# A change to a kernel

A Trainium2 kernel in raw Bass. Each change is traced through the code before it is run; then its result is given, and at the end why.

## The inputs

The reference program's inputs, by name, type and shape:

~~~text
x: float32 [3125, 64]
src: int32 [53125]
dst: int32 [53125]
edge_attr_8: float32 [53125, 8]
L0_gnn_Wq: float32 [64, 64]
L0_gnn_bq: float32 [64]
L0_gnn_Wk: float32 [64, 64]
L0_gnn_bk: float32 [64]
L0_gnn_Wv: float32 [64, 64]
L0_gnn_bv: float32 [64]
L0_gnn_Wo: float32 [64, 64]
L0_gnn_bo: float32 [64]
L1_gnn_W_P_w: float32 [64, 128]
L1_gnn_W_P_b: float32 [128]
L1_gnn_W_pos: float32 [1, 128]
L1_gnn_qT: float32 [2, 128, 128]
L1_gnn_kT: float32 [2, 128, 128]
L1_gnn_vT: float32 [2, 128, 128]
L1_gnn_ln_scale: float32 [2, 128]
L1_gnn_ln_bias: float32 [2, 128]
L1_gnn_inv_w: float32 [128, 64]
L1_gnn_inv_b: float32 [64]
~~~

## The kernel

This version passes the check below. Parts that the changes do not touch are left out, as marked.

~~~python
from contextlib import ExitStack
import concourse.bass as bass
from concourse import mybir
P = 128
N = 3125
E = 53125
D0, H0 = 64, 8
DM, H1 = 128, 4
LAYERS = 2
EP, ET = 125, 425
EG = 5
NEG = ET // EG
# ... lines 13 to 15 left out
TG = 4
SLOTS = 4
T = 448
# ... lines 19 to 21 left out
WP = [2 + H0, 2]
# ... lines 23 to 26 left out
assert EP * ET == E and T * P >= N + E and T % (TG * SLOTS) == 0 and NEG % 2 == 1
def build(nc, x, src, dst, edge_attr, wq, bq, wk, bk, wv, bv, wo, bo, wp, wpb, wpos, qT, kT, vT,
          ln_scale, ln_bias, inv_w, inv_b, out):
    f32, i32, f16 = mybir.dt.float32, mybir.dt.int32, mybir.dt.float16
# ... lines 31 to 33 left out
    ds = bass.ds
    ctx = ExitStack()
    with ctx:
        def sb(name, shape, dt=f32):
            return ctx.enter_context(nc.sbuf_tensor(name, shape, dt))
        def dram(name, shape, dt=f32):
            return nc.dram_tensor(name, shape, dt, kind="Internal").ap()
        def sem(name):
            return ctx.enter_context(nc.semaphore(name))
        sorted_d = [dram(f"sorted{k}_d", [P * T, WP[k]]) for k in range(2)]
        npos_d = [dram(f"npos{k}_d", [HI * P]) for k in range(2)]
        base_d = [dram(f"base{k}_d", [T]) for k in range(2)]
        basei_d = [dram(f"basei{k}_d", [T], i32) for k in range(2)]
        kv0_d = dram("kv0_d", [NPAD, 2 * D0])
        q0_d = dram("q0_d", [NWIN, D0])
        kv1_d = [dram(f"kv1_{l}_d", [NPAD, 2 * DM]) for l in range(LAYERS)]
        q1_d = [dram(f"q1_{l}_d", [NWIN, DM]) for l in range(LAYERS)]
        edge_d = [dram(f"edge{n}_d", [T * H0]) for n in range(3)]
        carry_d = [dram(f"carry{n}_d", [T * H0]) for n in range(2)]
        ident = sb("ident", [P, P])
        ident16 = sb("ident16", [P, P], f16)
        diff = sb("diff", [P, P])
        below = sb("below", [P, P])
        above = sb("above", [P, P])
        iota = sb("iota", [P, P])
        iota16 = sb("iota16", [P, P], f16)
# ... lines 60 to 65 stand in the diff
            for n in shape:
                size *= n
            ap = arena[:, start:start + size]
            if len(shape) == 2:
                ap = ap.rearrange("p (a b) -> p a b", a=shape[0])
            return ap
        sort_at = [ET * H0 + T * WP[0] + 2 * N + 2 * T * WP[1] + 11 * ET + 2 * T]
        def sort_part(rows, *shape, dt=f32):
            size = 1
            for n in shape:
                size *= n
            words = size if dt in (f32, i32) else -(-size // 2)
            ap = arena[0:rows, sort_at[0]:sort_at[0] + words]
            sort_at[0] += words + words % 2
            if dt is not f32:
                ap = ap.bitcast(dt)[:, 0:size]
            if len(shape) == 2:
                ap = ap.rearrange("p (a b) -> p a b", a=shape[0])
            if len(shape) == 3:
                ap = ap.rearrange("p (a b c) -> p a b c", a=shape[0], b=shape[1])
            return ap
        attr = arena[0:EP, 0:ET * H0].rearrange("p (t h) -> p t h", h=H0)
        empty = part(ET * H0, T, WP[0])
        npos_bc = part(ET * H0 + T * WP[0], N)
        o = ET * H0 + T * WP[0] + 2 * N + T * WP[1]
        ends_i = part(o, 2, ET).bitcast(i32)[0:EP]
        ends = part(o + 2 * ET, 2, ET)[0:EP]
        digit_i = part(o + 4 * ET, ET).bitcast(i32)[0:EP]
        key1 = [part(o + (5 + k) * ET, ET)[0:EP] for k in range(2)]
# ... lines 95 to 101 stand in the diff
        B16 = [sort_part(EP, 2, EG, P, dt=f16) for _ in range(2)]
        AT = [sort_part(HI, 2, EG, EP) for _ in range(2)]
        diag = [sort_part(EP, EG, EP, dt=f16) for _ in range(2)]
        zeros16 = sort_part(EP, P, dt=f16)
        nodes = sort_part(HI, P)
        Hs = [sort_part(HI, 2, P) for _ in range(2)]
        scr = [sort_part(P, 2, 2, P) for _ in range(2)]
        rank = [sort_part(EP, 2, EG) for _ in range(2)]
        first = [sort_part(EP, 2, EG) for _ in range(2)]
# ... lines 111 to 118 stand in the diff
        npos = [sb(f"npos{k}", [HI, P])[:, :] for k in range(2)]
        seed = [sb(f"seed{k}", [HI, P])[:, :] for k in range(2)]
        offs = [sb(f"offs{k}", [HI, 1])[:, :] for k in range(2)]
# ... lines 122 to 130 stand in the diff
        s_const = sem("s_const")
        s_mask = sem("s_mask")
        s_ends = sem("s_ends")
        s_attr = sem("s_attr")
        s_v = sem("s_v")
        s_key = sem("s_key")
        s_oh = sems("s_oh")
        s_ohu = sems("s_ohu")
        s_scan = sems("s_scan")
        s_offs = sems("s_offs")
# ... lines 141 to 146 left out
        s_basel = sems("s_basel")
# ... lines 148 to 152 left out
        s_look = sems("s_look")
        s_first = sems("s_first")
        s_h = sems("s_h")
        s_hs = sems("s_hs")
        s_pl = sems("s_pl")
        s_dig = sems("s_dig")
        s_row = sems("s_row")
        s_pay = sems("s_pay")
        s_sc = [[sem(f"s_sc{k}{n}") for n in range(2)] for k in range(2)]
        s_pat = sem("s_pat")
# ... lines 163 to 168 stand in the diff
            vcount[0] += 1
            ins.then_inc(s_v, 1)
            nc.vector.wait_ge(s_v, vcount[0])
        def since(eng, semaphore, value):
            if not isinstance(value, int) or value > 0:
                eng.wait_ge(semaphore, value)
        def in_pairs(eng, body):
            for b in range(2):
                body(b, 0, b, False)
            with eng.Fori(1, NEG // 2) as i:
                for b in range(2):
                    body(i * 2 + b, i, b, False)
            body(NEG - 1, NEG // 2, 0, True)
        iota_g = iota16[:, :].unsqueeze(1).to_broadcast([P, EG, P])
        H = [banks[k][0:HI, 0:P] for k in range(2)]
        KEYS = [[banks[2 + n][0:EP, k * P:k * P + EP] for n in range(2)] for k in range(2)]
        LOOK = [[banks[4 + n][0:EP, k * P:(k + 1) * P] for n in range(2)] for k in range(2)]
        OFFS = [banks[6 + k][0:HI, 0:1] for k in range(2)]
        ATP = [banks[6 + k][:, :].bitcast(f16)[0:HI, 0:EG * P].rearrange("p (j e) -> p j e", j=EG)
               for k in range(2)]
        BOTH = range(2)
        def sort_sync(sp):
            sp.wait_ge(s_pat, 1)
            for k in BOTH:
                sp.dma_start(sorted_d[k].rearrange("(p t) w -> p t w", p=P),
                             (empty, empty2)[k]).then_inc(s_fill, 16)
            for k in BOTH:
                sp.wait_ge(s_npos[k], 1)
                sp.dma_start(npos_d[k].rearrange("(h l) -> h l", h=HI), npos[k]).then_inc(s_nposd[k], 16)
            for k in BOTH:
                sp.wait_ge(s_nposd[k], 16)
                if k:
                    sp.wait_ge(s_base[0], 1)
                sp.dma_start(npos_bc[0:T // 4, :],
                             npos_d[k][0:N].partition_broadcast(T // 4)).then_inc(s_nposb[k], 16)
            for k in BOTH:
                sp.wait_ge(s_base[k], 1)
                sp.dma_start(base_d[k].rearrange("(p g) -> p g", g=4), basec[k]).then_inc(s_based[k], 16)
# ... lines 207 to 220 stand in the diff
                                    khi[k][:, cols].unsqueeze(2).to_broadcast([EP, EG, HI]), ALU.is_equal)
            nc.vector.tensor_tensor(B16[k][:, b, :, :], iota_g[0:EP, :, :],
                                    klo[k][:, cols].unsqueeze(2).to_broadcast([EP, EG, P]),
                                    ALU.is_equal).then_inc(s_oh[k], 1)
        def sort_vector(dve):
            for k in BOTH:
                key = 1 - k
                vstep(nc.vector.tensor_scalar(digit_i, ends_i[:, key, :], 7, None, ALU.logical_shift_right))
                vstep(nc.vector.tensor_copy(khi[k], digit_i))
                vstep(nc.vector.tensor_scalar(digit_i, ends_i[:, key, :], P - 1, None, ALU.bitwise_and))
                vstep(nc.vector.tensor_copy(klo[k], digit_i))
                nc.vector.tensor_scalar(key1[k], ends[:, key, :], 1.0, None, ALU.add)
                nc.vector.tensor_scalar(keyc[k], ends[:, key, :], -2048.0, None, ALU.add).then_inc(s_key, 1)
            dve.wait_ge(s_key, 2)
            def pass1(g, i, b, last):
                for k in BOTH:
                    since(dve, s_ohu[k], g - 1)
                    onehots(k, g, b)
            in_pairs(dve, pass1)
            for k in BOTH:
                dve.wait_ge(s_ohu[k], NEG)
                vstep(nc.vector.tensor_tensor(cnt[k], H[k], nullm[:, :], ALU.add))
                nc.vector.tensor_tensor_scan(incl[k], ones[0:HI, :], cnt[k], 0.0, ALU.mult,
                                             ALU.add).then_inc(s_scan[k], 1)
            for k in BOTH:
# ... lines 246 to 248 left out
                nc.vector.scalar_tensor_tensor(npos[k], incl[k], offs[k], cnt[k], ALU.add,
                                               ALU.subtract).then_inc(s_npos[k], 1)
                dve.wait_ge(s_npos[k], 1)
                nc.vector.tensor_scalar(seed[k], npos[k], 1.0, None, ALU.add).then_inc(s_seed[k], 1)
            for k in BOTH:
                onehots(k, 0, 0)
            def bases(k):
                dve.wait_ge(s_nposb[k], 16)
                for g in range(4):
                    vstep(nc.vector.tensor_scalar(npos_le[0:T // 4, :], npos_bc[0:T // 4, :],
                                                  thr[:, g:g + 1], 0.0, ALU.is_le, ALU.add,
                                                  accum_out=basec[k][:, g:g + 1]))
                vstep(nc.vector.tensor_scalar(basec[k], basec[k], -1.0, None, ALU.add))
                nc.vector.tensor_copy(basei[k], basec[k]).then_inc(s_base[k], 1)
            def tiles(g, i, b, last):
                for j in range(EG):
                    c = g * EG + j
                    n = (b + j) % 2
                    for k in BOTH:
                        if not last and j == (0, 2)[k]:
                            dve.wait_ge(s_h[k], g * EG + 1)
                            onehots(k, g + 1, 1 - b)
                    for k in BOTH:
                        since(dve, s_first[k], c - 1)
                        dve.wait_ge(s_bc[k], c + 1)
                    for k in BOTH:
                        nc.vector.scalar_tensor_tensor(
                            scr[k][0:EP, n, 0, 0:EP], KEYS[k][n], keyc[k][:, ds(c, 1)],
                            below[0:EP, 0:EP], ALU.is_equal, ALU.mult,
                            accum_out=rank[k][:, b, j:j + 1]).then_inc(s_rank[k], 1)
                    for k in BOTH:
                        dve.wait_ge(s_look[k], c + 1)
                    for k in BOTH:
                        nc.vector.scalar_tensor_tensor(
                            scr[k][0:EP, n, 1, :], LOOK[k][n], 1.0, B16[k][:, b, j, :],
                            ALU.mult, ALU.mult, accum_out=first[k][:, b, j:j + 1]).then_inc(s_first[k], 1)
                for k in BOTH:
                    dve.wait_ge(s_first[k], g * EG + EG)
                    nc.vector.tensor_tensor(place[k][:, b, :], rank[k][:, b, :], first[k][:, b, :],
                                            ALU.add).then_inc(s_pl[k], 1)
                for k in BOTH:
                    dve.wait_ge(s_pl[k], g + 1)
                    nc.vector.tensor_scalar(phi[k][:, b, :], place[k][:, b, :], 7, None,
                                            ALU.logical_shift_right)
                    nc.vector.tensor_scalar(plo[k][:, b, :], place[k][:, b, :], P - 1, None,
# ... lines 294 to 312 stand in the diff
                nc.tensor.matmul(H[k], zeros16[:, 0:HI], zeros16[:, :], start=True, stop=True,
                                 skip_group_check=True)
            def count(k, b, j):
                return nc.tensor.matmul(H[k], A16[k][:, b, j, :], B16[k][:, b, j, :], start=False,
                                        stop=True, skip_group_check=True)
            def hist(g, i, b, last):
                for k in BOTH:
                    pe.wait_ge(s_oh[k], g + 1)
                    for j in range(EG):
                        done = count(k, b, j)
                    done.then_inc(s_ohu[k], 1)
            in_pairs(pe, hist)
            for k in BOTH:
# ... lines 326 to 328 left out
            for k in BOTH:
# ... lines 330 to 332 left out
            def transposes(k, g, b):
                pe.wait_ge(s_oh[k], g + (NEG + 1))
                since(pe, s_ats[k], g)
                for j in range(EG):
                    done = nc.tensor.transpose(ATP[k][:, j, 0:EP], A16[k][:, b, j, :], ident16[0:EP, 0:EP])
                done.then_inc(s_at[k], 1)
            def tiles(g, i, b, last):
                for k in BOTH:
                    pe.wait_ge(s_ats[k], g + 1)
                for j in range(EG):
                    c = g * EG + j
                    for k in BOTH:
                        pe.wait_ge(s_hs[k], c + 1)
                        count(k, b, j).then_inc(s_h[k], 1)
                    n = (b + j) % 2
                    for k in BOTH:
                        pe.wait_ge(s_diag[k], c + 1)
                        for kk in BOTH:
                            since(pe, s_rank[kk], c - 1)
                        nc.tensor.matmul(KEYS[k][n], ones16[0:EP, 0:EP], diag[k][:, j, :],
                                         start=True, stop=True).then_inc(s_bc[k], 1)
                    for k in BOTH:
                        for kk in BOTH:
                            since(pe, s_first[kk], c - 1)
                        nc.tensor.matmul(LOOK[k][n], AT[k][:, b, j, :], Hs[k][:, n, :],
                                         start=True, stop=True).then_inc(s_look[k], 1)
                    if not last and j == 3:
                        for k in BOTH:
                            transposes(k, g + 1, 1 - b)
            for k in BOTH:
                transposes(k, 0, 0)
            in_pairs(pe, tiles)
        def sort_scalar(act):
            act.wait_ge(s_ends, 32)
            act.wait_ge(s_attr, 16)
            act.wait_ge(s_key, 2)
            def diagonal(k, g, j):
                nc.scalar.activation(diag[k][:, j, :], ident16[0:EP, 0:EP], ACT.Copy,
                                     scale=keyc[k][:, ds(g * EG + j, 1)]).then_inc(s_diag[k], 1)
            def transposed(k, g, b):
                act.wait_ge(s_at[k], g + 1)
                nc.scalar.copy(AT[k][:, b, :, :], ATP[k][:, :, 0:EP]).then_inc(s_ats[k], 1)
            def table(k, n, slot):
                act.wait_ge(s_h[k], n)
# ... lines 377 to 389 stand in the diff
                        table(k, c + 2, (b + j + 1) % 2)
                        if not last:
                            act.wait_ge(s_bc[k], c + 1)
                            diagonal(k, g + 1, j)
                    if not last and j == 3:
                        for k in BOTH:
                            transposed(k, g + 1, 1 - b)
            for k in BOTH:
                for j in range(EG):
                    diagonal(k, 0, j)
# ... lines 400 to 417 stand in the diff
        def gstep(ins):
            gcount[0] += 1
            ins.then_inc(s_g, 1)
            nc.gpsimd.wait_ge(s_g, gcount[0])
        def constants_gpsimd(gp):
            kw = dict(allow_small_or_imprecise_dtypes=True)
            nc.gpsimd.iota(diff[:, :], [[1, P]], base=0, channel_multiplier=-1, **kw)
            nc.gpsimd.iota(iota[:, :], [[1, P]], base=0, channel_multiplier=0, **kw)
            nc.gpsimd.iota(iota16[:, :], [[1, P]], base=0, channel_multiplier=0, **kw)
            nc.gpsimd.iota(nodes[:, :], [[1, P]], base=0, channel_multiplier=P, **kw)
# ... lines 428 to 431 left out
        def constants_vector(dve):
# ... lines 433 to 439 left out
            nc.vector.tensor_scalar(nullm[:, :], nodes[:, :], float(N), None, ALU.is_lt)
# ... lines 441 to 443 left out
            vstep(nc.vector.tensor_copy(ends[:, :, :], ends_i[:, :, :]))
        def loads_sync(sp):
            sp.dma_start(ends_i[:, 0, :], src.rearrange("(p t) -> p t", p=EP)).then_inc(s_ends, 16)
            sp.dma_start(ends_i[:, 1, :], dst.rearrange("(p t) -> p t", p=EP)).then_inc(s_ends, 16)
            sp.dma_start(attr, edge_attr.rearrange("(p t) h -> p t h", p=EP)).then_inc(s_attr, 16)
        stage0 = part(0, NB + 1, 3 * D0)
        values = part(0, T, D0)
        stage1 = part(0, NB + 1, 3 * DM)
        acc1 = part((NB + 1) * 3 * DM, 2, NWIN)
        odd1 = part(0, 2, NWIN)
        o = (NB + 1) * 3 * DM + 2 * NWIN
        emb = part(o, NWIN)
        cent = part(o + NWIN, NWIN)
        work1 = part(o + 2 * NWIN, NWIN)
        hT = cent[0:D0 + 1, :]
        den0 = work1[0:D0, :]
        hs = part(o - NWIN, NB, D0)
        sq = part(o - 2 * NWIN, NB, D0)
# ... lines 462 to 466 left out
        Wp = sb("Wp", [D0, DM])
        shift = sb("shift", [P, 2])
        W1 = sb("W1", [P, LAYERS, 3, DM])
# ... lines 470 to 475 left out
        idxs = sb("idxs", [P, SLOTS, TG], i32)
        kv = sb("kv", [P, SLOTS, TG, 2 * DM])
        acc0 = kv[:, :, :, :].rearrange("p a b c -> p (a b c)")[:, 0:NWIN]
        scratch = sb("scratch", [P, SLOTS * TG * DM + 2 * TG * P + 2 * TG * DM])
        qw = scratch[:, 0:SLOTS * TG * DM].rearrange("p (s j c) -> p s j c", s=SLOTS, j=TG)
        o = SLOTS * TG * DM
        RT = scratch[:, o:o + 2 * TG * P].rearrange("p (s c) -> p s c", s=2)
        prods = scratch[:, o + 2 * TG * P:]
        prod = prods.rearrange("p (s j c) -> p s j c", s=2, j=TG)
        odd0 = scratch[:, 0:NWIN]
        chain = scratch[0:H0, 0:5 * T].rearrange("p (n t) -> p n t", n=5)
        R = sb("R", [P, SLOTS, TG, P])
# ... lines 488 to 494 stand in the diff
        fwd = prods[:, 0:EH * P]
        bwd = vw[:, :, :, :].rearrange("p a b c -> p (a b c)")[:, 0:EH * P]
        gate = R[:, :, :, :].rearrange("p a b c -> p (a b c)")[:, 0:EH * P]
        gate2 = R[:, :, :, :].rearrange("p a b c -> p (a b c)")[:, EH * P:2 * EH * P]
        ends_f = sb("ends_f", [P, 3, EB])
        carries = sb("carries", [P, 2, EB])
        s_x = sem("s_x")
        s_w = sem("s_w")
        s_zero = sem("s_zero")
# ... lines 504 to 556 left out
        def fours(eng, stages):
# ... lines 558 to 563 left out
            lead = min(0, min(lag for lag, _ in stages))
# ... lines 565 to 571 left out
            for n in range((TI - 1) * SLOTS, NG + max(lag for lag, _ in stages)):
                step(n // SLOTS, n % SLOTS)
        def load_weights(sp):
# ... lines 575 to 593 left out
            w(invb[:, :], inv_b.partition_broadcast(P))
        wcount = [0]
        def zeros_gpsimd(gp):
            nc.gpsimd.memset(xs[:, NB - 1:NB, :], 0.0).then_inc(s_zero, 1)
            nc.gpsimd.memset(avg[:, :], 1.0 / DM)
# ... lines 599 to 607 left out
        def norm_vector(dve, n):
            if n == 0:
                hT_borders()
            vstep(nc.vector.tensor_reduce(mean[:, :], xs[:, :, :], AX.X, ALU.add))
            vstep(nc.vector.tensor_scalar(mean[:, :], mean[:, :], 1.0 / D0, None, ALU.mult))
            vstep(nc.vector.tensor_tensor(hs[:, :, :], xs[:, :, :],
                                          mean[:, :].unsqueeze(2).to_broadcast([P, NB, D0]), ALU.subtract))
            vstep(nc.vector.tensor_tensor(sq[:, :, :], hs[:, :, :], hs[:, :, :], ALU.mult))
            vstep(nc.vector.tensor_reduce(var[:, :], sq[:, :, :], AX.X, ALU.add))
            nc.vector.tensor_scalar(var[:, :], var[:, :], 1.0 / D0, 1e-5, ALU.mult, ALU.add).then_inc(s_var, 1)
            dve.wait_ge(s_std, n + 1)
            vstep(nc.vector.reciprocal(var[:, :], var[:, :]))
            vstep(nc.vector.tensor_tensor(hs[:, :, :], hs[:, :, :],
                                          var[:, :].unsqueeze(2).to_broadcast([P, NB, D0]), ALU.mult))
            nc.vector.tensor_scalar(hs[:, :, :], hs[:, :, :], 0.0, None, ALU.max).then_inc(s_hn, 1)
        TR = -(-NB // 4)
        def norm_scalar(act, n):
            act.wait_ge(s_var, n + 1)
            nc.scalar.activation(var[:, :], var[:, :], ACT.Sqrt).then_inc(s_std, 1)
            for g in range(TR):
                blocks = min(4, NB - g * 4)
                act.wait_ge(s_tp, n * TR + g + 1)
                nc.scalar.copy(hT[0:D0, g * 512:g * 512 + blocks * P],
# ... lines 631 to 640 left out
        def project_tensor(pe, n, lhs, rhs, cols):
            for b in range(NT):
                m = n * NT + b
                since(pe, s_pjs, m - 3)
                nc.tensor.matmul(banks[b % 4][:, 0:cols], lhs[:, b * P:(b + 1) * P], rhs, start=True,
                                 stop=True).then_inc(s_pj, 1)
        def project_scalar(act, n, stage, cols):
            for b in range(NT):
                act.wait_ge(s_pj, n * NT + b + 1)
                nc.scalar.copy(stage[:, b, :], banks[b % 4][:, 0:cols]).then_inc(s_pjs, 1)
# ... lines 651 to 655 left out
        def windows_sync(sp, n, k, q_d, width):
            sp.wait_ge(s_tab, 32 * (n + 1))
            sp.wait_ge(s_basel[k], 32)
            def load(i, s, g):
                since(sp, s_qe, g + (n * NG - SLOTS + 1))
                _, bases = nc.values_load_multi_w_load_instructions(
                    base_i[k][0:1, ds(g * TG, TG)], min_val=0, max_val=N - 1, engines=[mybir.EngineType.SP])
                for j in range(TG):
                    sp.dma_start(qw[:, s, j, 0:width], q_d[ds(bases[j], P), :]).then_inc(s_qw[s], 16)
            fours(sp, [(0, load)])
        def gather_gpsimd(gp, n, kv_d, width):
            gp.wait_ge(s_tab, 32 * (n + 1))
            def gather(i, s, g):
                gp.wait_ge(s_ix, g + (n * NG + 1))
                since(gp, s_prod, g + (n * NG - SLOTS + 1))
                since(gp, s_vw if n else s_vc, g + (n * NG - SLOTS + 1))
                gp.sem_inc(s_turn, 1)
                for j in range(TG):
                    gp.indirect_dma_start(
                        out=kv[:, s, j, 0:2 * width], out_offset=None, in_=kv_d,
                        in_offset=bass.IndirectOffsetOnAxis(ap=idxs[:, s, j:j + 1], axis=0)
                    ).then_inc(s_kv[s], 16)
            fours(gp, [(0, gather)])
        def rows(n, i):
            return i * (16 * TG) + (n * TI + 1) * 16 * TG
        def stage_indices(act, n, k):
            def fn(i, s, g):
                since(act, s_kv[s], rows(n, i) - 16 * TG)
                nc.scalar.copy(idxs[:, s, :], idx[k][:, ds(g * TG, TG)]).then_inc(s_ix, 1)
            return fn
        def copy_transposed(act, n):
            def fn(i, s, g):
                act.wait_ge(s_rt, g + (n * NG + 1))
                since(act, s_qe, g + (n * NG - 1))
                nc.scalar.copy(RT[:, s % 2, :], banks[s % 2][:, :]).then_inc(s_rts, 1)
            return fn
        def keep_values(act):
            def fn(i, s, g):
                act.wait_ge(s_kv[s], rows(0, i))
                nc.scalar.copy(values[:, ds(g * TG, TG), :], kv[:, s, :, 0:2 * D0][:, :, D0:2 * D0]
                               ).then_inc(s_vc, 1)
            return fn
        def one_hot(dve, n, k, ring):
            def fn(i, s, g):
                ring(i, s, g)
                nc.vector.tensor_tensor(R[:, s, :, :], iota[:, :].unsqueeze(1).to_broadcast([P, TG, P]),
                                        seg[k][:, ds(g * TG, TG)].unsqueeze(2).to_broadcast([P, TG, P]),
                                        ALU.is_equal).then_inc(s_R, 1)
            return fn
        def one_hot_scalar(act, nR, k, ring):
            def distance(i, s, g):
                ring(i, s, g)
                for j in range(TG):
                    done = nc.scalar.activation(R[:, s, j, :], iota[:, :], ACT.Abs, scale=-1.0,
                                                bias=seg[k][:, ds(g * TG + j, 1)])
# ... lines 711 to 716 left out
        def transposes(pe, n, nR):
            def fn(i, s, g):
                pe.wait_ge(s_R, g + (nR * NG + 1))
                since(pe, s_rts, g + (n * NG - 1))
# ... lines 721 to 724 left out
        def expand(pe, n, width):
            def fn(i, s, g):
                pe.wait_ge(s_rts, g + (n * NG + 1))
                pe.wait_ge(s_qw[s], rows(n, i))
                since(pe, s_prod, g + (n * NG - 1))
# ... lines 730 to 735 left out
        def logits(dve, n, width, heads):
            def times(i, s, g):
                dve.wait_ge(s_kv[s], rows(n, i))
                dve.wait_ge(s_qe, g + (n * NG + 1))
                since(dve, s_red, g + (n * NG - 1))
# ... lines 741 to 743 left out
            def total(i, s, g):
                dve.wait_ge(s_prod, g + (n * NG + 1))
                since(dve, s_lg, g + (n * NG - 1))
                nc.vector.tensor_reduce(red[:, s % 2, 0:TG * heads].rearrange("p (j h) -> p j h", j=TG),
                                        prod[:, s % 2, :, 0:width].rearrange("p j (h d) -> p j h d", h=heads),
                                        AX.X, ALU.add).then_inc(s_red, 1)
            return times, total
        def a_vector(dve):
            times, total = logits(dve, 0, D0, H0)
            def bias(i, s, g):
                dve.wait_ge(s_red, g + 1)
                at = S[0][:, ds(g * TG, TG), 2:2 + H0]
                nc.vector.scalar_tensor_tensor(
                    at, red[:, s % 2, :].rearrange("p (j h) -> p j h", j=TG), (D0 // H0) ** -0.5, at,
                    ALU.mult, ALU.add).then_inc(s_lg, 1)
            def ring(i, s, g):
                since(dve, s_rt, g - SLOTS + 1)
            fours(dve, [(0, one_hot(dve, 0, 0, ring)), (1, times), (1, total), (1, bias)])
        def max_tensor(pe):
            pe.wait_ge(s_lg, NG)
            for g in range(EB // 4):
                pe.wait_ge(s_ls, g + 1)
                since(pe, s_lts, g - 3)
# ... lines 767 to 771 left out
            for g in range(EB // 4):
                since(pe, s_sh, g - 3)
# ... lines 774 to 778 left out
        def max_scalar(act):
            act.wait_ge(s_lg, NG)
            act.wait_ge(s_qe, NG)
            for g in range(EB // 4):
                t = g * 4 * (P // H0)
                since(act, s_lt, g - 1)
                nc.scalar.copy(RT[:, g % 2, :].rearrange("p (t h) -> p t h", h=H0),
                               S[0][:, t:t + 4 * (P // H0), 2:2 + H0]).then_inc(s_ls, 1)
                act.wait_ge(s_lt, g + 1)
                nc.scalar.copy(LT[:, g * 512:(g + 1) * 512], banks[4 + g % 4][:, :]).then_inc(s_lts, 1)
            act.wait_ge(s_sh, EB // 4)
            at = S[0][:, :, 2:2 + H0]
            nc.scalar.activation(at, at, ACT.Exp).then_inc(s_ex, 1)
        def scans(c):
# ... lines 793 to 795 left out
            vstep(nc.vector.tensor_scalar(gate, gate, -BIG, None, ALU.add))
# ... lines 797 to 803 left out
        def max_vector(dve):
# ... lines 805 to 813 left out
            nc.vector.tensor_scalar(ends_f[:, 2, :], ends_f[:, 2, :], -BIG, None, ALU.add).then_inc(s_ed, 1)
# ... lines 815 to 822 left out
            for c in range(4):
                x = LT[:, c * EH * P:(c + 1) * EH * P].rearrange("p (b e) -> p b e", e=P)
                blocks = slice(c * EH, (c + 1) * EH)
                for n, e in enumerate((0, P - 1)):
                    g1 = red[:, n, 0:EH]
                    vstep(nc.vector.tensor_scalar(g1, x[:, :, e], FLOOR, 2 * BIG, ALU.is_gt, ALU.mult))
                    vstep(nc.vector.scalar_tensor_tensor(g1, g1, -BIG, carries[:, n, blocks], ALU.add,
# ... lines 830 to 834 left out
            for g in range(EB // 4):
                t = g * 4 * (P // H0)
                at = S[0][:, t:t + 4 * (P // H0), 2:2 + H0]
                dve.wait_ge(s_mt, g + 1)
                nc.vector.tensor_tensor(at, at, banks[4 + g % 4][:, :].rearrange("p (t h) -> p t h", h=H0),
                                        ALU.subtract).then_inc(s_sh, 1)
# ... lines 841 to 857 left out
        def add_sums(dve, m, k, acc, bank, apart):
            bases = [None] * TG
            def load(*tiles):
                def fn(i, s, g):
                    _, bases[tiles[0]:tiles[-1] + 1] = nc.values_load_multi_w_load_instructions(
                        base_i[k][0:1, ds(g * TG + tiles[0], len(tiles))], min_val=0, max_val=N - 1,
                        engines=[mybir.EngineType.DVE])
                return fn
            def fn(i, s, g):
                dve.wait_ge(s_sum, g + (m * NG + 1))
                for j in range(TG):
                    to, add = acc(bases[j], j), bank(s, j)
                    since(dve, s_acc, g * TG + (m * T + j + 1 - apart))
                    nc.vector.tensor_tensor(to, to, add, ALU.add).then_inc(s_acc, 1)
            return load, fn
        def b_vector(dve):
# ... lines 874 to 876 left out
            def weigh(i, s, g):
                since(dve, s_sum, g - 1)
                w = S[0][:, ds(g * TG, TG), 2:2 + H0].unsqueeze(3)
                nc.vector.tensor_tensor(
                    vw[:, s % 2, :, 0:D0].rearrange("p j (h d) -> p j h d", h=H0),
                    values[:, ds(g * TG, TG), :].rearrange("p j (h d) -> p j h d", h=H0),
                    w.to_broadcast([P, TG, H0, D0 // H0]), ALU.mult).then_inc(s_vw, 1)
            load, sums = add_sums(dve, 0, 0, lambda base, j: (acc0, odd0)[j % 2][:, ds(base, P)],
# ... lines 885 to 887 left out
            nc.vector.tensor_tensor(acc0[:, :], acc0[:, :], odd0, ALU.add).then_inc(s_both, 1)
        def b_scalar(act):
            def beside(i, s, g):
                since(act, s_sum, g - 1)
                w = S[0][:, ds(g * TG, TG), 2:2 + H0].unsqueeze(3)
                nc.scalar.copy(vw[:, s % 2, :, D0:2 * D0].rearrange("p j (h d) -> p j h d", h=H0),
                               w.to_broadcast([P, TG, H0, D0 // H0])).then_inc(s_wb, 1)
            def ring(i, s, g):
                since(act, s_sum, g - SLOTS + 1)
# ... lines 897 to 899 left out
        def b_tensor(pe):
            def fn(i, s, g):
# ... lines 902 to 904 left out
                since(pe, s_acc, (g - 1) * TG)
# ... lines 906 to 913 left out
        def out0_vector(dve):
            hT_borders()
            dve.wait_ge(s_den, 16)
            vstep(nc.vector.tensor_scalar(den0[:, :], den0[:, :], 1e-16, None, ALU.add))
# ... lines 918 to 920 left out
            for g in range(4):
                lo, hi = g * 7, min(g * 7 + 7, NB)
                dve.wait_ge(s_o, g + 1)
                vstep(nc.vector.tensor_tensor(
                    xs[:, lo:hi, :], xs[:, lo:hi, :],
                    banks[g][:, 0:(hi - lo) * D0].rearrange("p (b c) -> p b c", c=D0), ALU.add))
# ... lines 927 to 941 left out
        def c_vector(dve, l):
            n = l + 1
            times, total = logits(dve, n, DM, H1)
            def clip(i, s, g):
                dve.wait_ge(s_red, g + (n * NG + 1))
                since(dve, s_wt, g + (l * NG - 1))
                nc.vector.tensor_scalar(red[:, s % 2, 0:TG * H1], red[:, s % 2, 0:TG * H1], -10.0, 10.0,
                                        ALU.max, ALU.min).then_inc(s_lg, 1)
            def weigh(i, s, g):
                dve.wait_ge(s_vc, g + (n * NG + 1))
                since(dve, s_sum, g + (n * NG - 1))
                nc.vector.scalar_tensor_tensor(
                    wts[:, s % 2, :].rearrange("p (j h) -> p j h", j=TG),
                    seg[1][:, ds(g * TG, TG)].unsqueeze(2).to_broadcast([P, TG, H1]), 0.0,
# ... lines 956 to 958 left out
                nc.vector.tensor_tensor(
                    vw[:, s % 2, :, :].rearrange("p j (h d) -> p j h d", h=H1),
                    kv[:, s, :, DM:2 * DM].rearrange("p j (h d) -> p j h d", h=H1),
                    wts[:, s % 2, :].rearrange("p (j h) -> p j h", j=TG).unsqueeze(3)
                    .to_broadcast([P, TG, H1, DM // H1]),
                    ALU.mult).then_inc(s_vw, 1)
            load, sums = add_sums(dve, n, 1, lambda base, j: (acc1, odd1)[j % 2][:, :, ds(base, P)],
# ... lines 966 to 972 left out
        def c_scalar(act, l):
            n = l + 1
            def exp(i, s, g):
                act.wait_ge(s_lg, g + (n * NG + 1))
                nc.scalar.activation(red[:, s % 2, 0:TG * H1], red[:, s % 2, 0:TG * H1],
                                     ACT.Exp).then_inc(s_vc, 1)
            def beside(i, s, g):
                act.wait_ge(s_wt, g + (l * NG + 1))
                since(act, s_sum, g + (n * NG - 1))
                nc.scalar.copy(wx[:, s % 2, :, :].rearrange("p j (h d) -> p (j h) d", h=H1),
                               wts[:, s % 2, :].unsqueeze(2).to_broadcast([P, TG * H1, DM // H1])
# ... lines 984 to 989 stand in the diff
            n = l + 1
            def sums(i, s, g):
                pe.wait_ge(s_vw, g + (n * NG + 1))
                pe.wait_ge(s_wb, g + (n * NG + 1))
                since(pe, s_acc, g * TG + (n * T - TG))
                for j in range(TG):
                    to = banks[4 + 2 * (s % 2) + j // 2]
                    at = (j % 2) * 2 * P
                    nc.tensor.matmul(to[:, at:at + P], vw[:, s % 2, j, :], R[:, s, j, :], start=True,
                                     stop=True)
                    done = nc.tensor.matmul(
                        to[:, at + P:at + 2 * P], wx[:, s % 2, j, :], R[:, s, j, :], start=True, stop=True)
                done.then_inc(s_sum, 1)
            fours(pe, [(1, expand(pe, n, DM)), (0, transposes(pe, n, n + 1)), (2, sums)])
        def post_vector(dve, l):
            num, den = acc1[:, 0, :], acc1[:, 1, :]
            dve.wait_ge(s_acc, T * (l + 2))
            vstep(nc.vector.tensor_tensor(acc1[:, :, :], acc1[:, :, :], odd1[:, :, :], ALU.add))
            vstep(nc.vector.tensor_scalar(den, den, 1e-8, None, ALU.add))
            vstep(nc.vector.reciprocal(den, den))
            vstep(nc.vector.tensor_tensor(num, num, den, ALU.mult))
            nc.vector.tensor_tensor(num, num, emb[:, :], ALU.add).then_inc(s_c1x, 1)
            C = len(CHUNKS)
            for c, (lo, w) in enumerate(CHUNKS):
                dve.wait_ge(s_mm, 2 * C * l + c + 1)
                vstep(nc.vector.tensor_tensor(cent[:, lo:lo + w], num[:, lo:lo + w], banks[c][:, 0:w],
                                              ALU.subtract))
# ... lines 1017 to 1038 left out
            nc.scalar.activation(emb[:, :], cent[:, :], ACT.Identity, bias=lnb[:, l:l + 1],
                                 scale=lns[:, l:l + 1]).then_inc(s_emb, 1)
        block = ctx.enter_context(nc.Block())
        EMB = len(CHUNKS)
        @block.sync
        def _(sp):
            loads_sync(sp)
            load_x(sp)
            load_weights(sp)
            sort_sync(sp)
# ... lines 1049 to 1054 stand in the diff
                windows_sync(sp, l + 1, 1, q1_d[l], DM)
            full = (NB - 1) * P
            sp.wait_ge(s_fin, 4)
            sp.dma_start(out[0:full].rearrange("(b p) c -> p b c", p=P), xs[:, 0:NB - 1, :]).then_inc(s_out, 16)
            sp.dma_start(out[full:N], xs[0:N - full, NB - 1, :]).then_inc(s_out, 16)
            sp.wait_ge(s_out, 32)
        @block.gpsimd
        def _(gp):
            constants_gpsimd(gp)
# ... lines 1064 to 1076 stand in the diff
            max_vector(dve)
            b_vector(dve)
            out0_vector(dve)
            norm_vector(dve, 1)
            dve.wait_ge(s_w, wcount[0])
# ... lines 1082 to 1087 stand in the diff
                post_vector(dve, l)
            dve.wait_ge(s_xb, 1)
            for g in range(4):
                lo, hi = g * 7, min(g * 7 + 7, NB)
                dve.wait_ge(s_o, g + 5)
                nc.vector.tensor_tensor(xs[:, lo:hi, :], xs[:, lo:hi, :],
                                        banks[g][:, 0:(hi - lo) * D0].rearrange("p (b c) -> p b c", c=D0),
                                        ALU.add).then_inc(s_fin, 1)
        @block.scalar
        def _(act):
            sort_scalar(act)
# ... lines 1099 to 1105 stand in the diff
            b_scalar(act)
            norm_scalar(act, 1)
            act.wait_ge(s_xb, 1)
            embed_scalar(act)
            for l in range(LAYERS):
                project_scalar(act, l + 1, stage1, 3 * DM)
                c_scalar(act, l)
                post_scalar(act, l)
        @block.tensor
        def _(pe):
# ... lines 1116 to 1128 left out
            for l in range(LAYERS):
                pe.wait_ge(s_emb, EMB + l)
                project_tensor(pe, l + 1, emb, W1[:, l, :, :].rearrange("p a n -> p (a n)"), 3 * DM)
# ... lines 1132 to 1156 left out
~~~

## The check

Each version is built for the chip and then run in the instruction-level simulator with its race detector on. The run must end, and the outputs must be finite and agree with the reference within bounds. A version can fail by a data race, a semaphore race, a deadlock, NaN or inf, wrong values, a read of memory that it has not written, or a refusal by the build. The simulator fills memory that was never written with NaN and refuses most reads of bytes that still belong to an earlier tile.

## Change 1, to the kernel above

~~~diff
--- before.py
+++ after.py
@@ -60,6 +60,11 @@
         ones = sb("ones", [P, P])
         ones16 = sb("ones16", [P, P], f16)
         thr = sb("thr", [T // 4, 4])
+        seg = [sb(f"seg{k}", [P, T]) for k in range(2)]
+        idx = [sb(f"idx{k}", [P, T], i32) for k in range(2)]
+        wx = sb("wx", [P, 2, TG, DM])
+        row1 = sb("row1", [EP, 2, EG], i32)
+        pay1 = sb("pay1", [EP, 2, EG, WP[1]])
         arena = sb("arena", [P, T * D0])
         def part(start, *shape):
             size = 1
@@ -95,7 +100,7 @@
         keyc = [part(o + (7 + k) * ET, ET)[0:EP] for k in range(2)]
         khi = [part(o + (9 + k) * ET, ET).bitcast(f16)[0:EP, 0:ET] for k in range(2)]
         klo = [part(o + (9 + k) * ET, ET).bitcast(f16)[0:EP, ET:2 * ET] for k in range(2)]
-        base_bc = [part(o + 11 * ET + k * T, T) for k in range(2)]
+        base_bc = part(o + 11 * ET, T)
         npos_le = part(ET * H0 + T * WP[0] + N, N)
         empty2 = part(ET * H0 + T * WP[0] + 2 * N, T, WP[1])
         A16 = [sort_part(EP, 2, EG, HI, dt=f16) for _ in range(2)]
@@ -111,8 +116,11 @@
         place = [sort_part(EP, 2, EG, dt=i32) for _ in range(2)]
         phi = [sort_part(EP, 2, EG, dt=i32) for _ in range(2)]
         plo = [sort_part(EP, 2, EG, dt=i32) for _ in range(2)]
-        row = [sort_part(EP, 2, EG, dt=i32) for _ in range(2)]
-        pay = [sort_part(EP, 2, EG, WP[k]) for k in range(2)]
+        rows1 = idx[1][0:EP, 0:ET]
+        words1 = wx[:, :, :, :].rearrange("p a b c -> p (a b c)")[0:EP, 0:ET * WP[1]].rearrange(
+            "p (t w) -> p t w", w=WP[1])
+        row = sort_part(EP, 2, EG, dt=i32)
+        pay = sort_part(EP, 2, EG, WP[0])
         nullm = sort_part(HI, P)
         cnt = [sort_part(HI, P) for _ in range(2)]
         incl = [scr[k][0:HI, 0, 0, :] for k in range(2)]
@@ -122,9 +130,8 @@
         basec = [sb(f"basec{k}", [T // 4, 4])[:, :] for k in range(2)]
         basei = [sb(f"basei{k}", [T // 4, 4], i32)[:, :] for k in range(2)]
         base_i = [sb(f"base_i{k}", [1, T], i32) for k in range(2)]
-        S = [sb("S0", [P, T, WP[0]]), part(o + 11 * ET + 2 * T, T, WP[1])]
-        seg = [sb(f"seg{k}", [P, T]) for k in range(2)]
-        idx = [sb(f"idx{k}", [P, T], i32) for k in range(2)]
+        S = [sb("S0", [P, T, WP[0]]), wx[:, :, :, :].rearrange("p a b c -> p (a b c)")[:, 0:T * WP[1]].rearrange(
+            "p (t w) -> p t w", w=WP[1])]
         banks = [ctx.enter_context(nc.psum_tensor(f"bank{n}", [P, 512], f32)) for n in range(8)]
         def sems(name):
             return [sem(f"{name}{k}") for k in range(2)]
@@ -163,6 +170,7 @@
         s_fill = sem("s_fill")
         s_S = sems("s_S")
         s_seg = sem("s_seg")
+        s_kept = sem("s_kept")
         s_turn = sem("s_turn")
         vcount = [0]
         def vstep(ins):
@@ -207,14 +215,15 @@
                 sp.dma_start(basei_d[k].rearrange("(p g) -> p g", g=4), basei[k]).then_inc(s_based[k], 16)
             for k in BOTH:
                 sp.wait_ge(s_based[k], 32)
-                sp.dma_start(base_bc[k][:, :], base_d[k].partition_broadcast(P)).then_inc(s_basel[k], 16)
+                sp.dma_start((base_bc, seg[1])[k][:, :], base_d[k].partition_broadcast(P)).then_inc(s_basel[k], 16)
                 sp.dma_start(base_i[k][:, :],
                              basei_d[k].rearrange("(a n) -> a n", a=1)).then_inc(s_basel[k], 16)
-            for k in BOTH:
-                for b in range(2):
-                    sp.wait_ge(s_sc[k][b], 16 * EG * (NEG // 2 + 1 - b))
-                sp.dma_start(S[k][:, :, :],
-                             sorted_d[k].rearrange("(p t) w -> p t w", p=P)).then_inc(s_S[k], 16)
+            sorted_sync(sp, 0)
+        def sorted_sync(sp, k):
+            for b in range(2):
+                sp.wait_ge(s_sc[k][b], 16 * EG * (NEG // 2 + 1 - b))
+            sp.dma_start(S[k][:, :, :],
+                         sorted_d[k].rearrange("(p t) w -> p t w", p=P)).then_inc(s_S[k], 16)
         def onehots(k, g, b):
             cols = ds(g * EG, EG)
             nc.vector.tensor_tensor(A16[k][:, b, :, :], iota_g[0:EP, :, 0:HI],
@@ -294,19 +303,22 @@
                                             ALU.bitwise_and).then_inc(s_dig[k], 1)
                 for k in BOTH:
                     dve.wait_ge(s_dig[k], g + 1)
-                    since(dve, s_sc[k][b], i * (16 * EG))
-                    nc.vector.scalar_tensor_tensor(row[k][:, b, :], plo[k][:, b, :], float(T),
+                    if k == 0:
+                        since(dve, s_sc[0][b], i * (16 * EG))
+                    to = rows1[:, ds(g * EG, EG)] if k else row[:, b, :]
+                    nc.vector.scalar_tensor_tensor(to, plo[k][:, b, :], float(T),
                                                    phi[k][:, b, :], ALU.mult, ALU.add).then_inc(s_row[k], 1)
             in_pairs(dve, tiles)
             for k in BOTH:
                 bases(k)
-            for k in BOTH:
-                dve.wait_ge(s_S[k], 16)
-                dve.wait_ge(s_basel[k], 32)
-                nc.vector.scalar_tensor_tensor(seg[k][:, 0:T], S[k][:, :, 0:1].rearrange("p t w -> p (t w)"),
-                                               -1.0, base_bc[k][:, :], ALU.add, ALU.subtract)
-                nc.vector.tensor_copy(idx[k][:, :], S[k][:, :, 1:2].rearrange("p t w -> p (t w)")
-                                      ).then_inc(s_seg, 1)
+            windows_vector(dve, 0)
+        def windows_vector(dve, k):
+            dve.wait_ge(s_S[k], 16)
+            dve.wait_ge(s_basel[k], 32)
+            nc.vector.scalar_tensor_tensor(seg[k][:, 0:T], S[k][:, :, 0:1].rearrange("p t w -> p (t w)"),
+                                           -1.0, (base_bc, seg[1])[k][:, :], ALU.add, ALU.subtract)
+            nc.vector.tensor_copy(idx[k][:, :], S[k][:, :, 1:2].rearrange("p t w -> p (t w)")
+                                  ).then_inc(s_seg, 1)
         def sort_tensor(pe):
             pe.wait_ge(s_mask, 1)
             for k in BOTH:
@@ -377,13 +389,12 @@
                 nc.scalar.copy(Hs[k][:, slot, :], H[k]).then_inc(s_hs[k], 1)
             def tiles(g, i, b, last):
                 cols = ds(g * EG, EG)
+                since(act, s_sc[0][b], i * (16 * EG))
+                nc.scalar.copy(pay[:, b, :, 2:WP[0]], attr[:, cols, :])
                 for k in BOTH:
-                    since(act, s_sc[k][b], i * (16 * EG))
-                    if k == 0:
-                        nc.scalar.copy(pay[k][:, b, :, 2:WP[0]], attr[:, cols, :])
-                    nc.scalar.copy(pay[k][:, b, :, 0:1], key1[k][:, cols].unsqueeze(2))
-                    nc.scalar.copy(pay[k][:, b, :, 1:2],
-                                   ends[:, k, cols].unsqueeze(2)).then_inc(s_pay[k], 1)
+                    to = words1[:, cols, :] if k else pay[:, b, :, :]
+                    nc.scalar.copy(to[:, :, 0:1], key1[k][:, cols].unsqueeze(2))
+                    nc.scalar.copy(to[:, :, 1:2], ends[:, k, cols].unsqueeze(2)).then_inc(s_pay[k], 1)
                 for j in range(EG):
                     c = g * EG + j
                     for k in BOTH:
@@ -400,18 +411,29 @@
                 transposed(k, 0, 0)
                 table(k, 1, 0)
             in_pairs(act, tiles)
+        def scatter(gp, k, b, rows, words):
+            for j in range(EG):
+                gp.indirect_dma_start(
+                    out=sorted_d[k], out_offset=bass.IndirectOffsetOnAxis(ap=rows[:, b, j:j + 1], axis=0),
+                    in_=words[:, b, j, 0:WP[k]], in_offset=None).then_inc(s_sc[k][b], 16)
         def sort_gpsimd(gp):
             gp.wait_ge(s_fill, 32)
             def tiles(g, i, b, last):
-                for k in BOTH:
-                    gp.wait_ge(s_row[k], g + 1)
-                    gp.wait_ge(s_pay[k], g + 1)
-                    gp.sem_inc(s_turn, 1)
-                    for j in range(EG):
-                        gp.indirect_dma_start(
-                            out=sorted_d[k],
-                            out_offset=bass.IndirectOffsetOnAxis(ap=row[k][:, b, j:j + 1], axis=0),
-                            in_=pay[k][:, b, j, 0:WP[k]], in_offset=None).then_inc(s_sc[k][b], 16)
+                gp.wait_ge(s_row[0], g + 1)
+                gp.wait_ge(s_pay[0], g + 1)
+                gp.sem_inc(s_turn, 1)
+                scatter(gp, 0, b, row, pay)
+            in_pairs(gp, tiles)
+        def second_gpsimd(gp):
+            gp.wait_ge(s_row[1], NEG)
+            gp.wait_ge(s_pay[1], NEG)
+            def tiles(g, i, b, last):
+                since(gp, s_sc[1][b], i * (16 * EG))
+                nc.gpsimd.tensor_copy(row1[:, b, :], rows1[:, ds(g * EG, EG)])
+                nc.gpsimd.tensor_copy(pay1[:, b, :, :], words1[:, ds(g * EG, EG), :]).then_inc(s_kept, 1)
+                gp.wait_ge(s_kept, g + 1)
+                gp.sem_inc(s_turn, 1)
+                scatter(gp, 1, b, row1, pay1)
             in_pairs(gp, tiles)
         s_g = sem("s_g")
         gcount = [0]
@@ -488,7 +510,6 @@
         red = sb("red", [P, 2, TG * H0])
         wts = sb("wts", [P, 2, TG * H1])
         vw = sb("vw", [P, 2, TG, DM])
-        wx = sb("wx", [P, 2, TG, DM])
         LT = kv[:, :, :, :].rearrange("p a b c -> p (a b c)")[:, 0:T * H0]
         EB = T * H0 // P
         EH = EB // 4
@@ -984,6 +1005,7 @@
                                ).then_inc(s_wb, 1)
             def ring(i, s, g):
                 since(act, s_sum, g + (n * NG - SLOTS + 1))
+            act.wait_ge(s_seg, 2)
             distance, at_zero = one_hot_scalar(act, n + 1, 1, ring)
             fours(act, [(2, beside), (0, copy_transposed(act, n)), (-1, distance), (-3, stage_indices(act, n, 1)), (1, exp), (-1, at_zero)])
         def c_tensor(pe, l):
@@ -1049,6 +1071,7 @@
             tables_sync(sp, 0, stage0, D0, q0_d, kv0_d)
             windows_sync(sp, 0, 0, q0_d, D0)
             max_sync(sp)
+            sorted_sync(sp, 1)
             out0_sync(sp)
             for l in range(LAYERS):
                 tables_sync(sp, l + 1, stage1, DM, q1_d[l], kv1_d[l])
@@ -1064,13 +1087,13 @@
             zeros_gpsimd(gp)
             sort_gpsimd(gp)
             gather_gpsimd(gp, 0, kv0_d, D0)
+            second_gpsimd(gp)
             for l in range(LAYERS):
                 gather_gpsimd(gp, l + 1, kv1_d[l], DM)
         @block.vector
         def _(dve):
             constants_vector(dve)
             sort_vector(dve)
-            dve.wait_ge(s_seg, 2)
             dve.wait_ge(s_x, 32)
             norm_vector(dve, 0)
             a_vector(dve)
@@ -1082,6 +1105,8 @@
             vstep(nc.vector.tensor_tensor(shift[:, 0:1], shift[:, 0:1], shift[:, 1:2], ALU.add))
             nc.vector.tensor_tensor(xs[:, :, :], xs[:, :, :], invb[:, :].unsqueeze(1).to_broadcast([P, NB, D0]),
                                     ALU.add).then_inc(s_xb, 1)
+            windows_vector(dve, 1)
+            dve.wait_ge(s_seg, 2)
             for l in range(LAYERS):
                 dve.wait_ge(s_emb, EMB + l)
                 c_vector(dve, l)
@@ -1099,7 +1124,7 @@
             norm_scalar(act, 0)
             act.wait_ge(s_fill, 32)
             project_scalar(act, 0, stage0, 3 * D0)
-            act.wait_ge(s_seg, 2)
+            act.wait_ge(s_seg, 1)
             act.wait_ge(s_tab, 32)
             fours(act, [(-3, stage_indices(act, 0, 0)), (0, copy_transposed(act, 0)), (1, keep_values(act))])
             max_scalar(act)
~~~

### Trace

1. The diff, in order.
 - `seg`, `idx`, `wx` are allocated earlier under the same shapes; `row1` [125,2,5] i32 and `pay1` [125,2,5,2] are new.
 - `base_bc` becomes one T-wide part.
 - `rows1` views `idx[1]`, `words1` views `wx`; `row` and `pay` are now single, for sort 0.
 - `S[1]` moves from the arena to `wx`; the old `seg`/`idx` lines go; semaphore `s_kept` is added.
 - The base broadcast for k=1 lands in `seg[1]`; `sorted_sync` and `windows_vector` are split per k.
 - The DVE and ACT tile bodies write `rows1`/`words1` for k=1 without an `s_sc[1]` wait.
 - `scatter` and `second_gpsimd` are added; the later `wx` allocation goes.
 - `c_scalar` waits `s_seg` 2; SP runs `sorted_sync(sp, 1)` after `max_sync`; Pool runs the second scatter after gather 0; DVE drops its early `s_seg` wait and runs `windows_vector(dve, 1)` before the layers; ACT's early wait falls to 1.

2. Shapes. `wx` has 2*4*128 = 1024 words per partition. `words1` takes 425*2 = 850 and `S[1]` takes 448*2 = 896, so both fit. `rows1` takes 425 of 448 columns on 125 of 128 partitions. `base_bc` starts at its old first place and `sort_at` is unchanged, so the parts do not collide. The new tensors add 40 + 80 bytes per partition, and `wx` only moves in the code.

3. Does every scatter operand have a writer under its new name? Trip g=0: DVE writes `rows1[:, 0:5]` and increments `s_row[1]`; ACT writes both words of `words1[:, 0:5, :]` and increments `s_pay[1]`. Trip g=41 fills columns 205 to 209, and g=84 fills 420 to 424. Nothing is reused, so the removed `s_sc[1]` waits guarded nothing that remains. `gp.wait_ge(s_row[1], NEG)` and `gp.wait_ge(s_pay[1], NEG)` need 85 each, and 85 tile bodies run. Every element is written before Pool reads it.

4. Does the staging buffer get overwritten under a scatter in flight? At g=2i+b the wait is `s_sc[1][b]` ≥ 80i. Slot 0 at g=0 waits nothing; at g=2 it waits 80, all five earlier scatters of that slot at 16 each; at g=42 (i=21) it waits 1680; at g=84 (i=42) it waits 3360, and exactly 42 uses have been issued. All increments so far are required, so no partial mixture meets it. The index copy has no increment, but the payload copy after it has `s_kept`, and the scatter follows `wait_ge(s_kept, g + 1)`. Each Q7 core handles its share of instructions in turn, and the Trainium skill's GPSIMD Engine Reference says completion needs all eight cores. The second completion therefore covers the first. Closed.

5. Is the Pool copy legal and exact? Both sides are SBUF. Row numbers stay below 128*448 = 57344, exact in fp32 if the copy converts; the payload is fp32 to fp32.

6. `S[1]` and `words1` share bytes. Can the load of sorted rows land while Pool still reads `words1`? `sorted_sync` waits `s_sc[1][0]` ≥ 16*5*43 = 3440 and `s_sc[1][1]` ≥ 16*5*42 = 3360, the full totals. The last scatter is issued after `s_kept` 85, after the last read of `words1`. The same chain puts the last read of `rows1` before `windows_vector(dve, 1)` writes `idx[1]`, through `dve.wait_ge(s_S[1], 16)`.

7. Next user of `wx`: `beside` in `c_scalar`. It could overwrite `S[1]` while DVE reads it. `act.wait_ge(s_seg, 2)` stands before the `fours` call, and the second increment is on the `tensor_copy` that is the last reader of `S[1]`. Printed code in phase b uses `vw`, not `wx`. Ordered.

8. `seg[1]` holds the bases from the sort until `windows_vector(dve, 1)`. That step waits `s_basel[1]` ≥ 32, both DMAs. The operation reads and writes `seg[1][:, 0:T]` at identical addresses, element by element, so each base is read before its place is replaced. Printed phases a and b use `seg[0]`. ACT and DVE readers of `seg[1]` stand behind `s_seg` 2.

9. ACT's early wait at 1. The first increment comes from the k=0 `tensor_copy` on DVE, since k=1 runs much later in that queue; it covers `idx[0]` and the preceding `seg[0]` write. ACT then overwrites the arena through `values`. Remaining arena readers: ACT's reads of `key1`, `ends`, `attr` precede it; sort 0's scatters ended before `s_S[0]`; DVE's `bases(1)` precedes `windows_vector(dve, 0)`; sort 1's pending data lie in `idx[1]` and `wx`. The base broadcast for k=1 targets `seg[1]`, outside the arena. No reader is left behind.

10. The removed `dve.wait_ge(s_seg, 2)` after the sort. Is `seg[0]` read too soon by DVE's own `one_hot`? `norm_vector` lies between, with many `vstep` waits on later DVE instructions, and in-order completion covers the two window writes. For write-after-read, `hT_borders` may write near `base_bc`; its lines are left out. The read of `base_bc` is one instruction before the index copy on the same queue. The Trainium skill's VectorE page says a next op that is not held can start earlier, and its warnings on missing semaphores concern a read after a write. Here the reader is earlier, streaming ahead, with a full 448-element copy between. No printed line makes that a conflict, though this is the weakest ordering in the change.

11. Deadlock test. Gather 0 needs `s_tab`, `s_ix`, `s_prod`, `s_vc`, produced by SP, ACT and DVE before any wait on sort 1. Pool then enters `second_gpsimd`, whose inputs were complete at the end of the sort. SP blocks in `sorted_sync(sp, 1)` only on Pool. DVE may wait for `out0_sync` behind it, but Pool does not wait for DVE there. `windows_vector(dve, 1)` then finds `s_S[1]` coming, and ACT's wait for `s_seg` 2 follows from it. ACT's `embed_scalar` work, left out, stands before that wait, and DVE waits `s_emb` only after `windows_vector`. No cycle in the printed lines.

12. DRAM. Scatters into `sorted_d[1]` follow `gp.wait_ge(s_fill, 32)` at the head of `sort_gpsimd`, both fills landed. The payload width is `WP[1]` = 2, matching `pay1`.

13. Weighing. The riskiest new access is the load of `S[1]` over `words1` in `wx`; it is closed by the full-count waits on `s_sc[1]` together with `s_kept`. The remaining doubt is the dropped self-wait before `norm_vector`, with `hT_borders` hidden. The forecast is that the version runs to the end with unchanged values.

Verdict before the run: it passes the check (chance of passing: 83 in 100).

### Result

The version failed with a data race.

~~~text
RaceCondition: Single-core race (core 0)
WRITE(arena) without proper synchronization with prior op READ(arena) which is DVE instruction #3104, but this WRITE is only synchronized with DVE instructions through #3103.
Prior Instruction I-4013 : DVE TensorScalarPtr wait:S[s_basel0]>=32 out=[dt.float32@seg0_set:[[448, 128], [1, 448]]] in=[dt.float32@S0_set:[[4480, 128], [10, 448]], -1, dt.float32@arena_set+19701:[[28672, 128], [1, 448]]] op0=AluOpType.add reverse0=False op1=AluOpType.subtract reverse1=False apply_transpose=False is_tensor_scalar_addr=False is_scalar_tensor_tensor=True is_tensor_tensor_scan=False negate_second_output=False 
Current Instruction I-4017 : DVE Memset out=[dt.float32@arena_set+1854976:[[28672, 1], [1, 3328]]] mode=Const constant=1065353216  update:S[s_v]++1
~~~

## Trying a fix

Step 10 named this ordering and let it pass. I-4013 reads `base_bc` at columns 19701 to 20148; I-4017, likely in `hT_borders`, fills 19968 to 23295 of partition 64. The diff deleted DVE's `s_seg` wait; waiting for 1 restores what window 0 needs.

~~~diff
--- before.py
+++ after.py
@@ -1095,4 +1095,5 @@
             constants_vector(dve)
             sort_vector(dve)
+            dve.wait_ge(s_seg, 1)
             dve.wait_ge(s_x, 32)
             norm_vector(dve, 0)
~~~

The first `s_seg` increment sits on the copy behind the read, so waiting for it covers both DVE instructions before `norm_vector` writes the arena. It needs nothing of sort 1's scatters, so no cycle arises; the second increment follows this wait in DVE's own order. `windows_vector(dve, 1)` already has its wait. The remaining risk is a fault hidden behind this first stop, in the late Pool scatter or in left-out lines, which seems modest. Chance of passing: 85 in 100.

The patched version passed the check.

The run confirms that one wait for the first `s_seg` increment ends the race, and that no second fault stood behind it in the check; the patched version was not run on a chip. The patch cures the fault for the check. It gives up only letting the DVE start `norm_vector` before the copy into `idx[0]` is known to be complete; the late second sort stays as the change made it.

## Why change 1 failed

The rule comes from the message: a write by the DVE needs a wait or an explicit drain that covers the DVE's own earlier read of the same bytes, and queue order alone does not satisfy the checker. Before the change, `dve.wait_ge(s_seg, 2)` protected these lines by waiting for copies issued after the reads.

By the Trainium skill's VectorE page, a model, an instruction whose output starts in another quadrant than the last SBUF output is held until all earlier Vector instructions finish. The copy's output starts at partition 0 and the memset's at 64, so by that model the memset starts only after the read has finished.

On a chip. Only the checker objects to this; by the code and the pages no harm to the result on a chip follows (not run).

The trace in hindsight. Step 10 reached the place and closed it wrongly. Its "with many `vstep` waits" holds for the read of `seg[0]` by `one_hot`, but `if n == 0:` / `hT_borders()` stands ahead of every `vstep` printed in `norm_vector`, so those waits do not order a write in that helper. It then excused the write over `base_bc` because "a full 448-element copy" lies between, and took queue order as enough for a write after a read. The kernel itself shows the habit of waiting, with `vstep` and with the removed line. The printed `hT = cent[0:D0 + 1, :]` and `cent = part(o + NWIN, NWIN)` already put `hT` in the arena, so the overlap could be suspected without the left-out body of `hT_borders`. Its columns depend on `NB` and `NWIN`, whose definitions are left out. That the memset stands in `hT_borders` is inferred: its partition 64 is row `D0` of `hT`.

Step 9's "No reader is left behind" listed arena readers against ACT's `values` only; it never set the read in `windows_vector(dve, 0)` against the DVE's own next arena write. Step 13 turned the open doubt into a pass. The counts in steps 2 to 4 and 6 hold.

To carry over. When a split or delayed stage takes a same-engine wait with it, find the accesses before the removed line that no other wait covers and the accesses after it, inside called helpers too. If two of them are DVE instructions that share bytes and one is a write, this checker asks for a wait or an explicit drain between them, write after read included.
